# A change to a kernel

A Trainium2 kernel in Tile for eight cores. Each change is traced through the code before it is run; then its result is given, and at the end why.

## The inputs

From the reference program:

~~~python
kernel_name = 'mk_xattn_ffn_d1_seqx_r8_cacaa6'
~~~

The reference program's inputs, by name, type and shape, before any split over the cores:

~~~text
x: bfloat16 [128, 64, 128]
ctx_1024: bfloat16 [128, 64, 128]
L0_xattn_w: bfloat16 [1, 1, 128]
L0_xattn_u: bfloat16 [1, 1, 128]
L0_ffn_Ws1: bfloat16 [128, 512]
L0_ffn_bs1: bfloat16 [512]
L0_ffn_Ws2: bfloat16 [256, 128]
L0_ffn_bs2: bfloat16 [128]
L0_ffn_We1: bfloat16 [12, 128, 768]
L0_ffn_be1: bfloat16 [12, 768]
L0_ffn_We2: bfloat16 [12, 384, 128]
L0_ffn_be2: bfloat16 [12, 128]
L0_ffn_Wr: bfloat16 [128, 12]
L0_ffn_br: bfloat16 [12]
~~~

## The kernel

This version passes the check below.

~~~python
import concourse.tile as tile
from concourse import mybir, bass
from concourse.libnrt import PhysicalAddress, logical_to_physical_core_id
from concourse.replica_groups import get_dma_mask_from_physical
dt = mybir.dt
AF = mybir.ActivationFunctionType
OP = mybir.AluOpType
AX = mybir.AxisListType
F32, BF, FH = dt.float32, dt.bfloat16, dt.float16
E, CAP, TAU, LAST = 12, 256, 1.5, 2
def input_shard_spec():
    s = ("core_a", "core_b", "hbm")
    return {"x": (s, None, None), "ctx_1024": (s, None, None)}
def kernel(tc, ins, outs):
    nc = tc.nc
    V, A, T, G = nc.vector, nc.scalar, nc.tensor, nc.gpsimd
    out = outs[0]
    with (
        tc.tile_pool(name="sb", bufs=1) as sb,
        tc.tile_pool(name="wk", bufs=2) as wk,
        tc.tile_pool(name="pacc", bufs=1, space=bass.MemoryType.PSUM) as pacc,
        tc.tile_pool(name="ps", bufs=6, space=bass.MemoryType.PSUM) as ps,
    ):
        def bank(shape, dtype=F32):
            return ps.tile(shape, dtype, name="bk", tag="bk")
        c_sb = [sb.tile([128, 4, 128], BF, name="c_sb%d" % h) for h in range(2)]
        x_sb = [sb.tile([128, 4, 128], BF, name="x_sb%d" % h) for h in range(2)]
        tokv = lambda t: t.rearrange("b t d -> (b t) d").rearrange("(h p k) d -> h p k d", h=2, k=4)
        wu = sb.tile([128, 2], BF, name="wu")
        nc.scalar.dma_start(c_sb[1][:], tokv(ins["ctx_1024"])[1])
        A.preload_act_table_set("natural_log_exp_and_others")
        nc.sync.dma_start(c_sb[0][:], tokv(ins["ctx_1024"])[0])
        nc.sync.dma_start(wu[:, 0:1], ins["L0_xattn_w"].rearrange("a b c -> c (a b)"))
        nc.sync.dma_start(x_sb[0][:], tokv(ins["x"])[0])
        nc.sync.dma_start(wu[:, 1:2], ins["L0_xattn_u"].rearrange("a b c -> c (a b)"))
        nc.sync.dma_start(x_sb[1][:], tokv(ins["x"])[1])
        wr = sb.tile([128, E], BF, name="wr")
        nc.sync.dma_start(wr[:], ins["L0_ffn_Wr"][:])
        brow = sb.tile([128, 12], BF, name="brow")
        V.memset(brow[:], 0.0)
        nc.sync.dma_start(brow[0:1, :], ins["L0_ffn_br"][:].unsqueeze(0))
        ws1 = sb.tile([128, 512], BF, name="ws1")
        nc.sync.dma_start(ws1[:], ins["L0_ffn_Ws1"][:])
        ws2 = sb.tile([128, 2, 128], BF, name="ws2")
        nc.sync.dma_start(ws2[:], ins["L0_ffn_Ws2"].rearrange("(p c) d -> p c d", c=2))
        bs1 = sb.tile([128, 2, 2], BF, name="bs1")
        nc.sync.dma_start(bs1[:], ins["L0_ffn_bs1"].rearrange("(a p c) -> p a c", a=2, c=2))
        be1 = sb.tile([E, 768], BF, name="be1")
        nc.sync.dma_start(be1[:], ins["L0_ffn_be1"][:])
        b2 = sb.tile([13, 128], BF, name="b2")
        nc.sync.dma_start(b2[0:12, :], ins["L0_ffn_be2"][:])
        nc.sync.dma_start(b2[12:13, :], ins["L0_ffn_bs2"][:].unsqueeze(0))
        w1 = sb.tile([128, E, 768], BF, name="w1")
        w2 = sb.tile([128, E, 3, 128], BF, name="w2")
        for q in range(4):
            s = slice(3 * q, 3 * q + 3)
            nc.sync.dma_start(w1[:, s, :], ins["L0_ffn_We1"][s].rearrange("e d h -> d e h"))
            nc.sync.dma_start(w2[:, s], ins["L0_ffn_We2"][s].rearrange("e (p c) d -> p e c d", c=3))
        ones = sb.tile([128, 128], BF, name="ones")
        ident = sb.tile([128, 128], BF, name="ident")
        V.memset(ones[:], 1.0)
        G.affine_select(ident[:], ones[:], [[1, 128]], OP.is_equal, 0.0, base=0, channel_multiplier=-1)
        W = sb.tile([128, 9, 128], BF, name="W")
        G.tensor_copy(W[:, 3, :], ident[:])
        G.tensor_copy(W[:, 5, :], ident[:])
        onf = sb.tile([128, 256], F32, name="onf")
        V.memset(onf[:], 1.0)
        eps = sb.tile([128, 1], F32, name="eps")
        V.memset(eps[:], 1e-5)
        neg = sb.tile([128, 1], F32, name="neg")
        V.memset(neg[:], -1.0)
        idx = sb.tile([128, 208], dt.uint16, name="idx")
        V.memset(idx[:, 192:208], 0)
        c128 = sb.tile([128, 1], F32, name="c128")
        V.memset(c128[:], 128.0)
        U = sb.tile([128, 128], BF, name="U")
        G.affine_select(U[:], ones[:], [[1, 128]], OP.is_gt, 0.0, base=0, channel_multiplier=-1)
        Wd = sb.tile([128, 8, 13], BF, name="Wd")
        V.memset(Wd[:, :, 12:13], 1.0)
        io12 = sb.tile([128, E], F32, name="io12")
        G.iota(io12[:], [[1, E]], base=0, channel_multiplier=0, allow_small_or_imprecise_dtypes=True)
        vals = [sb.tile([128, 2, 8], FH, name="vals%d" % h) for h in range(2)]
        for h in range(2):
            G.iota(vals[h][:, 0, :], [[128, 4], [0, 2]], base=1 + 512 * h, channel_multiplier=1, allow_small_or_imprecise_dtypes=True)
        PE, ACT, DVE, POOL = mybir.EngineType.PE, mybir.EngineType.Activation, mybir.EngineType.DVE, mybir.EngineType.Pool
        io256 = sb.tile([128, 256, 8], FH, name="io256")
        R = sb.tile([128, 8, 8, 16], FH, name="R")
        iof = sb.tile([128, 640], FH, name="iof")
        flg = sb.tile([128, 2, 4, 2], BF, name="flg")
        late = sb.tile([1, 1], dt.int32, name="late")
        bsc = sb.tile([128, 2, 2], F32, name="bsc")
        def moreconst():
            G.iota(io256[:], [[1, 256], [0, 8]], base=0, channel_multiplier=0, allow_small_or_imprecise_dtypes=True)
            G.tensor_copy(R[:], ident[:].rearrange("p (m q) -> p m q", m=8).unsqueeze(2).to_broadcast([128, 8, 8, 16]))
            G.iota(iof[:], [[1, 640]], base=0, channel_multiplier=0, allow_small_or_imprecise_dtypes=True)
            G.tensor_copy(bsc[:], bs1[:])
        with tc.manual_schedule(engines={PE, ACT, DVE, POOL}):
            warm = bank([128, 512])
            ewp = sb.tile([128, 5], F32, name="ewp")
            dk = sb.tile([128, 256], F32, name="dk")
            acc = [pacc.tile([128, 4, 128], F32, name="acc%d" % h) for h in range(2)]
            S = [sb.tile([128, 4, 2, 128], BF, name="S%d" % h) for h in range(2)]
            FF = [sb.tile([128, 258], BF, name="FF%d" % h) for h in range(2)]
            GG = [sb.tile([128, 258], BF, name="GG%d" % h) for h in range(2)]
            xT = [sb.tile([128, 4, 128], BF, name="xT%d" % h) for h in range(2)]
            xTa = sb.tile([128, 8, 128], BF, name="xTa")
            t = {}
            def tl(name, h, shape, dtype=F32):
                t[name, h] = sb.tile(shape, dtype, name="%s_%d" % (name, h))
                return t[name, h]
            def turn(h):
                t["cT", h] = bank([128, 4, 128], BF)
                for b in range(4):
                    T.transpose(t["cT", h][:, b, :], c_sb[h][:, b, :], ident[:])
            def addx(h):
                T.matmul(acc[h][:], ident[:], x_sb[h][:], start=True, stop=False, skip_group_check=True)
            def ek(h):
                A.activation(S[h][:, :, 0, :], t["cT", h][:], AF.Exp)
            def pv(h):
                V.tensor_tensor(S[h][:, :, 1, :], t["cT", h][:], S[h][:, :, 0, :], OP.mult)
            def zs(h):
                z = t["z", h] = bank([128, 2, 256])
                for d in range(2):
                    for i in range(4):
                        b = 3 - i if d == 0 else i
                        T.matmul(z[:, d, :], W[:, b if d == 0 else 3 - b, :], S[h][:, b, :, :], start=(i == 0), stop=(i == 3))
            def scan(h):
                z = t["z", h]
                V.tensor_tensor_scan(FF[h][:, 1:257], dk[:], z[:, 0, :], 0.0, OP.mult, OP.add)
                V.tensor_tensor_scan(GG[h][:, 255::-1], dk[:], z[:, 1, ::-1], 0.0, OP.mult, OP.add)
                V.memset(FF[h][:, 0:256:16], 0.0)
            def edge(h):
                V.memset(GG[h][:, 16:258:16], 0.0)
            def stat(h, tag, src, bs):
                if ("st" + tag, h) not in t:
                    tl("st" + tag, h, [128, 4, 6])
                    tl("mv" + tag, h, [128, 4, 2])
                for b in bs:
                    V.bn_stats(t["st" + tag, h][:, b, :], src(b))
            def aggr(h, tag):
                for b in range(4):
                    V.bn_aggr(t["mv" + tag, h][:, b, :], t["st" + tag, h][:, b, :])
            def stats1(h, bs=range(4)):
                stat(h, "1", lambda b: x_sb[h][:, b, :], bs)
            def stats2(h, bs=range(4)):
                stat(h, "2", lambda b: t["xb", h][b // 2][:, b % 2, :], bs)
            def rstd(h, tag):
                rs = tl("rs" + tag, h, [128, 4])
                A.activation(rs[:], t["mv" + tag, h][:, :, 1], AF.Ln, bias=eps[:])
                A.activation(rs[:], rs[:], AF.Exp, scale=-0.5)
            def er(h):
                rs, mv = t["rs1", h], t["mv1", h]
                rn, mr = tl("rn", h, [128, 4]), tl("mr", h, [128, 4])
                tl("er", h, [128, 4, 128])
                G.tensor_scalar(rn[:], rs[:], -1.0, None, OP.mult)
                G.tensor_tensor(mr[:], mv[:, :, 0], rs[:], OP.mult)
            def er2(h, bs=range(4)):
                for b in bs:
                    A.activation(t["er", h][:, b, :], x_sb[h][:, b, :], AF.Exp, bias=t["mr", h][:, b:b + 1], scale=t["rn", h][:, b:b + 1])
            def loc(h, s):
                o = t["o%d" % s, h] = bank([128, 4, 128])
                for m in range(4):
                    T.matmul(o[:], S[h][:, m, s, :], W[:, 4 - m:8 - m, :], start=(m == 0), stop=False)
            def car(h, s):
                o = t["o%d" % s, h]
                T.matmul(o[:], FF[h][:, 128 * s:128 * s + 128], W[:, 5:9, :], start=False, stop=False)
                T.matmul(o[:], GG[h][:, 1 + 128 * s:129 + 128 * s], W[:, 0:4, :], start=False, stop=True)
            def den(h, bs=slice(0, 4)):
                if ("d2", h) not in t:
                    tl("d2", h, [128, 4, 128])
                    tl("res", h, [128, 4, 128], BF)
                V.scalar_tensor_tensor(t["d2", h][:, bs], t["er", h][:, bs], 1.0, t["o0", h][:, bs], OP.add, OP.mult)
            def inv(h, bs=slice(0, 4)):
                d2 = t["d2", h]
                A.activation(d2[:, bs], d2[:, bs], AF.Ln)
                A.activation(d2[:, bs], d2[:, bs], AF.Exp, scale=-1.0)
            def res(h, bs=slice(0, 4)):
                V.tensor_tensor(t["res", h][:, bs], t["o1", h][:, bs], t["d2", h][:, bs], OP.mult)
            hi, lo = slice(2, 4), slice(0, 2)
            def addx2(h):
                xb = t["xb", h] = [bank([128, 2, 128]), bank([128, 2, 128])]
                for i, bs in ((1, hi), (0, lo)):
                    T.matmul(xb[i][:], ident[:], x_sb[h][:, bs, :], start=True, stop=False)
            def add(h, bs):
                T.matmul(t["xb", h][bs.start // 2][:], ident[:], t["res", h][:, bs, :], start=False, stop=True)
            def addr(h):
                T.matmul(acc[h][:], ident[:], t["res", h][:], start=False, stop=False, skip_group_check=True)
            def shift(h):
                V.scalar_tensor_tensor(tl("nm", h, [128, 4])[:], t["mv2", h][:, :, 0], -1.0, t["rs2", h][:], OP.mult, OP.mult)
            def apply(h, eng, bs):
                rs, xb, nm = t["rs2", h], t["xb", h], t["nm", h]
                if ("xf", h) not in t:
                    tl("xf", h, [128, 4, 128], BF)
                    t["xp", h] = bank([128, 4, 128], BF)
                for b in bs:
                    xf, rb, nb = t["xf", h][:, b, :], rs[:, b:b + 1], nm[:, b:b + 1]
                    if eng is A:
                        A.activation(xf, xb[b // 2][:, b % 2, :], AF.Identity, bias=nb, scale=rb)
                    else:
                        V.tensor_scalar(xf, xb[b // 2][:, b % 2, :], rb, nb, OP.mult, OP.add)
            def turn2(h):
                for b in (2, 3, 0, 1):
                    T.transpose(t["xp", h][:, b, :], t["xf", h][:, b, :], ident[:])
            def evac(h):
                V.tensor_copy(xT[h][:], t["xp", h][:])
                G.tensor_copy(xTa[:, 4 * h:4 * h + 4, :], xT[h][:])
            def logit(h):
                lp = t["lp", h]
                for b in range(4):
                    T.matmul(lp[:, b, :], xT[h][:, b, :], wr[:], start=False, stop=(b == 3))
            def prelogit(h):
                t["lpb", h] = bank([128, 512])
                lp = t["lp", h] = t["lpb", h][:, 0:48].rearrange("p (b e) -> p b e", b=4)
                T.matmul(lp, ones[:], brow[:].unsqueeze(1).to_broadcast([128, 4, E]), start=True, stop=False)
            def top(h, bs=range(4)):
                if 0 in bs:
                    tl("m8", h, [128, 4, 8])
                for b in bs:
                    V.max(t["m8", h][:, b, :], t["lp", h][:, b, :])
            def where(h):
                mi = tl("mi", h, [128, 4, 8], dt.uint32)
                for b in range(4):
                    V.max_index(mi[:, b, :], t["m8", h][:, b, :], t["lp", h][:, b, :])
            def onehot(h):
                oh = tl("oh", h, [128, 4, 2, E], BF)
                V.tensor_tensor(oh[:], io12[:].unsqueeze(1).unsqueeze(1).to_broadcast([128, 4, 2, E]), t["mi", h][:, :, 0:2].unsqueeze(3).to_broadcast([128, 4, 2, E]), OP.is_equal)
            def mark(h):
                oh = t["oh", h]
                V.tensor_tensor(tl("mk", h, [128, 4, E], BF)[:], oh[:, :, 0], oh[:, :, 1], OP.add)
            def weights(h):
                m8 = t["m8", h]
                ed = tl("ed", h, [128, 4])
                G.tensor_tensor(ed[:], m8[:, :, 0], m8[:, :, 1], OP.subtract)
                A.activation(ed[:], ed[:], AF.Tanh, scale=0.5 / TAU)
                G.tensor_scalar(vals[h][:, 1, 0::2], ed[:], 0.5, 0.5, OP.mult, OP.add)
                G.tensor_scalar(vals[h][:, 1, 1::2], ed[:], -0.5, 0.5, OP.mult, OP.add)
            def precum():
                c1 = t["cum1"] = bank([128, 512])
                cum = t["cum", 1] = c1[:, 0:60].rearrange("p (b e) -> p b e", b=5)
                for b in range(4):
                    T.matmul(cum, ones[:], t["mk", 0][:, b:b + 1, :].to_broadcast([128, 5, E]), start=(b == 0), stop=False)
            def cumul(h):
                mk = t["mk", h]
                if h == 0:
                    t["cum", 0] = c0[:, 0:60].rearrange("p (b e) -> p b e", b=5)
                cum = t["cum", h]
                T.matmul(cum[:, 0:4, :], U[:], mk[:], start=(h == 0), stop=False)
                for k in (2, 1, 0):
                    n = 4 if h and k == 0 else 3 - k
                    T.matmul(cum[:, k + 1:k + 1 + n, :], ones[:], mk[:, k:k + 1, :].to_broadcast([128, n, E]), start=False, stop=(k == 0))
            def fill():
                sh = tl("sh", 1, [128, E], BF)
                A.activation(sh[:], t["cum", 1][:, 4, :], AF.Relu, bias=c128[:], scale=-1.0)
                T.matmul(t["cum", 1][:, 1:4, :], ident[:], sh[:].unsqueeze(1).to_broadcast([128, 3, E]), start=False, stop=True, skip_group_check=True)
            def payload(h):
                Bm = tl("Bm", h, [128, 2, 8, E], FH)
                G.tensor_tensor(Bm[:], t["oh", h][:].rearrange("p b k e -> p (b k) e").unsqueeze(1).to_broadcast([128, 2, 8, E]), vals[h][:].unsqueeze(3).to_broadcast([128, 2, 8, E]), OP.mult)
            wT = sb.tile([13, 8, 128], BF, name="wT")
            def gates(h):
                Bm = t["Bm", h]
                G.tensor_tensor(Wd[:, 4 * h:4 * h + 4, 0:12], Bm[:, 1, 0::2, :], Bm[:, 1, 1::2, :], OP.add)
            def turn3(to):
                for b in range(8):
                    T.transpose(to[:, b, :], Wd[:, b, :], ident[:])
            def place(h, step):
                if step == 0:
                    tmp = tl("tmp", h, [128, 4, 2, E])
                    V.tensor_tensor(tmp[:], t["cum", h][:, 0:4, :].unsqueeze(2).to_broadcast([128, 4, 2, E]), t["oh", h][:], OP.mult)
                    return
                qv = tl("qv", h, [128, 4, 2], FH)
                with nc.allow_low_precision("slot positions are integers below 2048"):
                    V.reduce_sum(qv[:], t["tmp", h][:], AX.X)
            def flag(h):
                if h == 0:
                    G.tensor_scalar(flg[:, 0, 0:3], t["qv", 0][:, 0:3], 128.0, None, OP.is_ge)
                    G.tensor_scalar(flg[:, 0, 3:4], t["qv", 0][:, 3:4], 256.0, None, OP.is_ge)
                else:
                    G.tensor_scalar(flg[:, 1], t["qv", 1][:], 256.0, None, OP.is_ge)
            def spread(h, part):
                lo = t["qv", h][:].rearrange("p b k -> p (b k)").unsqueeze(1)
                if part < 2:
                    if part == 0:
                        tl("am", h, [128, 128, 8], FH)
                    s = slice(4 * part, 4 * part + 4)
                    V.tensor_tensor(t["am", h][:, :, s], io256[:, 128 * h:128 * h + 128, 0:4], lo[:, :, s].to_broadcast([128, 128, 4]), OP.is_equal)
                else:
                    am2, o, j = tl("am2", h, [128, 128, 2], FH), 128 - 128 * h, 6 - 6 * h
                    V.tensor_tensor(am2[:], io256[:, o:o + 128, 0:2], lo[:, :, j:j + 2].to_broadcast([128, 128, 2]), OP.is_equal)
            def slots(h, part):
                if part < 2:
                    for j in range(4 * part, 4 * part + 4):
                        T.matmul(tp[:, h, :, :], t["am", h][:, :, j], t["Bm", h][:, :, j, :], start=(h + j == 0), stop=False, skip_group_check=True)
                else:
                    for j in range(2):
                        T.matmul(tp[:, 1 - h, :, :], t["am2", h][:, :, j], t["Bm", h][:, :, 6 - 6 * h + j, :], start=False, stop=(h == 1 and j == 1), skip_group_check=True)
            acts = [[sb.tile([128, 512], BF, name="acts%d%d" % (h, c)) for c in range(2)] for h in range(2)]
            def supg(h, c):
                t["pg", h, c] = bank([128, 512])
                T.matmul(t["pg", h, c][:], ws1[:, 256 + c:512:2], xT[h][:], start=True, stop=True)
            def supa(h, c):
                t["pa", h, c] = bank([128, 512])
                T.matmul(t["pa", h, c][:], ws1[:, c:256:2], xT[h][:], start=True, stop=True)
            def sup(h, c):
                supg(h, c)
                supa(h, c)
            def sact(h, c):
                gl = t["gls", h, c] = sb.tile([128, 512], BF, name="gls%d%d" % (h, c))
                A.activation(gl[:], t["pg", h, c][:], AF.Gelu, bias=bsc[:, 1, c:c + 1])
            def smul(h, c):
                V.scalar_tensor_tensor(acts[h][c][:], t["pa", h, c][:], bsc[:, 0, c:c + 1], t["gls", h, c][:], OP.add, OP.mult)
            def sdown(h):
                for b in range(4):
                    for c in range(2):
                        T.matmul(acc[h][:, b, :], acts[h][c][:, 128 * b:128 * b + 128], ws2[:, c, :], start=False, stop=False, skip_group_check=True)
            def bias2():
                for b in range(8):
                    T.matmul(acc[b // 4][:, b % 4, :], wT[:, b, :], b2[:], start=False, stop=False, skip_group_check=True)
            bcol = sb.tile([128, 72], F32, name="bcol")
            def bias(cols):
                for i in range(6):
                    o = (i // 3) * 384 + i % 3
                    T.matmul(cols[:, 12 * i:12 * i + 12], be1[:, o:o + 382:3], ident[0:E, 0:E], start=True, stop=True)
            def warmup(to, n, start=True):
                for _ in range(n):
                    T.matmul(to, ones[:], ones[:], start=start, stop=start, skip_group_check=not start)
            def ews(j, c, k):
                A.activation(ewp[:, j:j + 1], wu[:, c:c + 1], AF.Exp, scale=k)
            def diag(blk, j, eng=V):
                eng.tensor_scalar(W[:, blk, :], ident[:], ewp[:, j:j + 1], None, OP.mult)
            warmup(warm[:, 0:128], 18)
            turn(0)
            ews(0, 0, 1.0)
            ews(1, 0, 2.0)
            ek(0)
            ews(2, 0, 3.0)
            ews(3, 0, 4.0)
            diag(2, 0)
            diag(1, 1)
            turn(1)
            ek(1)
            ews(4, 1, 1.0)
            A.activation(dk[:], onf[:], AF.Copy, scale=ewp[:, 3:4])
            pv(0)
            diag(0, 2)
            stats1(0, (0, 1, 2))
            pv(1)
            stats1(0, (3,))
            aggr(0, "1")
            warmup(warm[:, 0:128], 8)
            zs(0)
            zs(1)
            diag(4, 4, G)
            G.tensor_copy(W[:, 6:9, :], W[:, 2::-1, :])
            rstd(0, "1")
            er(0)
            V.memset(dk[:, ::16], 0.0)
            stats1(1)
            aggr(1, "1")
            er2(0, (0, 1))
            rstd(1, "1")
            er(1)
            er2(0, (2, 3))
            er2(1)
            moreconst()
            loc(0, 0)
            scan(0)
            edge(0)
            loc(1, 0)
            scan(1)
            car(0, 0)
            den(0)
            edge(1)
            loc(0, 1)
            car(1, 0)
            den(1, hi)
            den(1, lo)
            inv(0)
            car(0, 1)
            res(0, hi)
            res(0, lo)
            inv(1)
            addx2(0)
            loc(1, 1)
            add(0, hi)
            add(0, lo)
            car(1, 1)
            stats2(0, (2, 3, 0, 1))
            aggr(0, "2")
            rstd(0, "2")
            res(1, hi)
            res(1, lo)
            shift(0)
            addx2(1)
            add(1, hi)
            add(1, lo)
            stats2(1, (2, 3, 0, 1))
            apply(0, A, (2, 3, 0))
            aggr(1, "2")
            rstd(1, "2")
            apply(0, V, (1,))
            addx(0)
            addx(1)
            addr(0)
            addr(1)
            turn2(0)
            prelogit(0)
            warmup(t["lpb", 0][:, 256:384], 8, False)
            shift(1)
            apply(1, A, (2, 3))
            apply(1, V, (0, 1))
            A.preload_act_table_set("gelu_and_others")
            evac(0)
            turn2(1)
            logit(0)
            prelogit(1)
            warmup(t["lpb", 1][:, 256:384], 5, False)
            evac(1)
            top(0)
            where(0)
            logit(1)
            sup(0, 0)
            c0 = t["cum0"] = bank([128, 512])
            warmup(c0[:, 256:384], 7)
            top(1, (0, 1))
            onehot(0)
            top(1, (2, 3))
            mark(0)
            where(1)
            weights(0)
            sact(0, 0)
            payload(0)
            cumul(0)
            precum()
            warmup(c0[:, 256:384], 5, False)
            onehot(1)
            mark(1)
            place(0, 0)
            place(0, 1)
            cumul(1)
            supg(0, 1)
            weights(1)
            payload(1)
            fill()
            supa(0, 1)
            sact(0, 1)
            tp4 = bank([128, 512])
            tp = tp4[:, 0:48].rearrange("p (a b e) -> p a b e", a=2, b=2)
            bias(tp4[:, 64:136])
            spread(0, 0)
            slots(0, 0)
            place(1, 0)
            spread(0, 2)
            slots(0, 2)
            place(1, 1)
            spread(0, 1)
            flag(0)
            gates(0)
            flag(1)
            gates(1)
            ip = bank([128, 512])
            supg(1, 0)
            slots(0, 1)
            sact(1, 0)
            spread(1, 0)
            slots(1, 0)
            spread(1, 2)
            slots(1, 2)
            warmup(ip[:, 256:384], 3)
            spread(1, 1)
            slots(1, 1)
            supa(1, 0)
            t16 = sb.tile([128, 2, E], FH, name="t16")
            A.activation(t16[:], tp[:, :, 0, :], AF.Relu, bias=neg[:])
            smul(0, 0)
            warmup(ip[:, 256:384], 4)
            for m in range(8):
                T.matmul(ip[:, 0:192].rearrange("p (e i m) -> p i e m", i=2, m=8)[:, :, :, m], R[:, m, :, :].rearrange("p a q -> p (a q)"), t16[:], start=True, stop=True)
            T.matmul(ip[:, 192:208], ones[:], flg[:].rearrange("p h b k -> p (h b k)"), start=True, stop=True)
            A.activation(idx[:, 0:192], ip[:, 0:192], AF.Copy)
            smul(0, 1)
            tk = sb.tile([128, 2, E], F32, name="tk")
            V.tensor_scalar(tk[:, 0, :], tp[:, 0, 0, :], -1.0, None, OP.add)
            V.tensor_scalar(tk[:, 1, :], tp[:, 1, 0, :], -385.0, None, OP.add)
            tw = sb.tile([128, 2, E], F32, name="tw")
            V.tensor_copy(tw[:], tp[:, :, 1, :])
            V.reduce_max(late[:], ip[0:1, 192:208], AX.X)
            V.tensor_copy(bcol[:], tp4[:, 64:136])
            sup(1, 1)
            sact(1, 1)
            smul(1, 0)
            smul(1, 1)
            wTp = bank([13, 8, 128], BF)
            turn3(wTp)
            A.activation(wT[:], wTp[:], AF.Copy)
            sdown(0)
            b1 = lambda i, e: bcol[:, 12 * i + e:12 * i + e + 1]
            xflat = xTa[:].rearrange("p b q -> p (b q)")
            def gather(e):
                xg = t["xg", e] = wk.tile([128, 258], BF, name="xg", bufs=5)
                G.indirect_copy(xg[:], xflat, idx[:, 16 * e:16 * e + 17], True)
            def up(e):
                xg = t["xg", e]
                act = t["act", e] = wk.tile([128, 3, CAP], BF, name="act", bufs=3)
                for c in range(3):
                    hp = bank([128, 2, CAP])
                    if e + c == 0:
                        warmup(hp[:, 0, 0:128], 1)
                    T.matmul(hp[:, 1, :], w1[:, e, 384 + c:768:3], xg[:, :CAP], start=True, stop=True)
                    T.matmul(hp[:, 0, :], w1[:, e, c:384:3], xg[:, :CAP], start=True, stop=True)
                    gl = wk.tile([128, CAP], BF, name="gl", bufs=4)
                    A.activation(gl[:], hp[:, 1, :], AF.Gelu, bias=b1(3 + c, e))
                    V.scalar_tensor_tensor(act[:, c, :], hp[:, 0, :], b1(c, e), gl[:], OP.add, OP.mult)
            def down(e):
                act = t["act", e]
                yp = bank([128, 2, 128])
                yw = t["yw", e] = wk.tile([128, 2, 128], BF, name="yw", bufs=3)
                for i in range(2):
                    for c in range(3):
                        T.matmul(yp[:, i, :], act[:, c, 128 * i:128 * i + 128], w2[:, e, c, :], start=(c == 0), stop=(c == 2))
                for i in range(2):
                    A.activation(yw[:, i, :], yp[:, i, :], AF.Copy, scale=tw[:, i, e:e + 1])
            def onto(e):
                for i in range(2):
                    cm = t["cm", e, i] = wk.tile([128, 640], BF, name="cm", bufs=6)
                    V.tensor_scalar(cm[:], iof[:], tk[:, i, e:e + 1], None, OP.is_equal)
            def combine(e):
                for i in range(2):
                    for b in range(5):
                        T.matmul(acc[(3 * i + b) // 4][:, (3 * i + b) % 4, :], t["cm", e, i][:, 128 * b:128 * b + 128], t["yw", e][:, i, :], start=False, stop=(e == E - 1 and i == 1), skip_group_check=True)
            def dense(e, h, wd, g, a):
                act = wk.tile([128, 3, 512], BF, name="dact", bufs=1)
                one = lambda ap, i: ap[:, bass.ds(e + i, 1)]
                flat = lambda ap: ap.rearrange("p a c -> p (a c)")
                src = xflat[:, 512 * h:512 * h + 512]
                for c in range(3):
                    T.matmul(g[:], flat(w1[:, bass.ds(e, 1), 384 + c:768:3]), src, start=True, stop=True)
                    T.matmul(a[:], flat(w1[:, bass.ds(e, 1), c:384:3]), src, start=True, stop=True)
                    gl = wk.tile([128, 512], BF, name="dgl", bufs=2)
                    A.activation(gl[:], g[:], AF.Gelu, bias=one(bcol, 12 * (3 + c)))
                    V.scalar_tensor_tensor(act[:, c, :], a[:], one(bcol, 12 * c), gl[:], OP.add, OP.mult)
                y = g[:].rearrange("p (b d) -> p b d", b=4)
                yw = wk.tile([128, 4, 128], BF, name="dyw", bufs=1)
                for b in range(4):
                    for c in range(3):
                        T.matmul(y[:, b, :], act[:, c, 128 * b:128 * b + 128], flat(w2[:, bass.ds(e, 1), c, :]), start=(c == 0), stop=(c == 2))
                for b in range(4):
                    A.activation(yw[:, b, :], y[:, b, :], AF.Copy, scale=one(wd, 12 * (4 * h + b)))
                T.matmul(acc[h][:], ident[:], yw[:], start=False, stop=False, skip_group_check=True)
            def overflow():
                some = nc.values_load(late[0:1, 0:1], min_val=0, max_val=1024)
                with tc.If(some > 0):
                    wd = sb.tile([128, 96], F32, name="wd")
                    md = sb.tile([128, 96], BF, name="md")
                    nd = sb.tile([1, E, 2], dt.int32, name="nd")
                    fd = sb.tile([1, 3, E], F32, name="fd")
                    lim = sb.tile([1, 2], dt.int32, name="lim")
                    dr = sb.tile([128, 2, 8, E], F32, name="dr")
                    pg, pa = bank([128, 512]), bank([128, 512])
                    cp = pg[:, 0:96].rearrange("p (e h b) -> p e h b", e=E, h=2)
                    for h in range(2):
                        V.tensor_tensor(dr[:, h], t["Bm", h][:, 1], flg[:, h].rearrange("p b k -> p (b k)").unsqueeze(2).to_broadcast([128, 8, E]), OP.mult)
                    V.tensor_tensor(wd[:].rearrange("p (h b e) -> p h b e", h=2, b=4), dr[:, :, 0:8:2], dr[:, :, 1:8:2], OP.add)
                    V.tensor_scalar(md[:], wd[:], 0.0, None, OP.is_gt)
                    T.matmul(cp, ones[:], md[:].rearrange("p (b e) -> p e b", b=8), start=True, stop=True)
                    V.reduce_sum(fd[:, 0, :], cp[0:1].rearrange("p e h b -> p e (h b)"), AX.X)
                    with nc.allow_low_precision("counts and expert numbers are small integers"):
                        V.reduce_sum(nd[:], cp[0:1], AX.X)
                        V.tensor_scalar(fd[:, 0, :], fd[:, 0, :], 0.0, None, OP.is_gt)
                        V.scalar_tensor_tensor(fd[:, 1, :], io12[0:1], 1.0, fd[:, 0, :], OP.add, OP.mult)
                        V.scalar_tensor_tensor(fd[:, 2, :], io12[0:1], -float(E), fd[:, 0, :], OP.add, OP.mult)
                        V.reduce_max(lim[:, 1:2], fd[:, 1, :], AX.X)
                        V.tensor_reduce(fd[:, 0, 0:1], fd[:, 2, :], AX.X, OP.min)
                        V.tensor_scalar(lim[:, 0:1], fd[:, 0, 0:1], float(E), None, OP.add)
                    first = nc.values_load(lim[0:1, 0:1], min_val=0, max_val=E - 1)
                    last = nc.values_load(lim[0:1, 1:2], min_val=0, max_val=E)
                    with tc.For_i(first, last, 1) as e:
                        for h in (1, 0):
                            n = nc.values_load(nd[0:1, bass.ds(e, 1), h], (PE, ACT, DVE), min_val=0, max_val=512)
                            with tc.If(n > 0):
                                dense(e, h, wd, pg, pa)
            def uph(e, i, cs=range(3)):
                rhs = t["xg", e][:, 128 * i:128 * i + 128]
                for c in cs:
                    hp = t["hp", e, i, c] = bank([128, 4, 128])
                    T.matmul(hp[:, 1], w1[:, e, 384 + c:768:3], rhs, start=True, stop=True)
                    T.matmul(hp[:, 0], w1[:, e, c:384:3], rhs, start=True, stop=True)
            def gelh(e, i):
                act = t["acth", e, i] = wk.tile([128, 3, 128], BF, name="acth", bufs=3)
                for c in range(3):
                    hp = t["hp", e, i, c]
                    gl = wk.tile([128, 128], BF, name="glh", bufs=4)
                    A.activation(gl[:], hp[:, 1], AF.Gelu, bias=b1(3 + c, e))
                    V.scalar_tensor_tensor(act[:, c, :], hp[:, 0], b1(c, e), gl[:], OP.add, OP.mult)
            def downh(e, i):
                act, yp = t["acth", e, i], t["hp", e, i, 2][:, 2]
                for c in range(3):
                    T.matmul(yp, act[:, c, :], w2[:, e, c, :], start=(c == 0), stop=(c == 2))
            def ywh(e, i, eng):
                yp = t["hp", e, i, 2][:, 2]
                yw = t["ywh", e, i] = wk.tile([128, 128], BF, name="ywh", bufs=3)
                if eng is A:
                    A.activation(yw[:], yp, AF.Copy, scale=tw[:, i, e:e + 1])
                else:
                    V.tensor_scalar(yw[:], yp, tw[:, i, e:e + 1], None, OP.mult)
            def ontoh(e, i):
                cm = t["cm", e, i] = wk.tile([128, 640], BF, name="cmh", bufs=2 * LAST)
                G.tensor_scalar(cm[:], iof[:], tk[:, i, e:e + 1], None, OP.is_equal)
            def combineh(e, i):
                for b in range(5):
                    k = 3 * i + b
                    T.matmul(acc[k // 4][:, k % 4, :], t["cm", e, i][:, 128 * b:128 * b + 128], t["ywh", e, i][:], start=False, stop=(e == E - 1 and i == (k > 2)), skip_group_check=True)
            ev = sb.tile([128, 8, 1024], BF, name="ev")
            o1, o2 = ev[:, 0, 0:384], ev[:, 0, 384:1024]
            FULL = E - LAST
            units = [(e, 2) for e in range(FULL)] + [(e, i) for i in range(2) for e in range(FULL, E)]
            gather(0)
            gather(1)
            overflow()
            assert LAST == 2
            a0, b0, a1, bb = units[FULL:]
            for s in range(FULL + 2):
                e, i = units[s]
                if i == 2:
                    up(e)
                else:
                    uph(e, i)
                    gelh(e, i)
                if s < E - 2:
                    gather(s + 2)
                if s == E - 3:
                    for u in units[FULL:]:
                        ontoh(*u)
                if s == 0:
                    sdown(1)
                if s == 1:
                    bias2()
                if 1 <= s <= FULL:
                    onto(s - 1)
                    down(s - 1)
                if s == FULL + 1:
                    downh(*a0)
                    ywh(*a0, A)
                if s >= 2:
                    combine(s - 2)
            uph(*a1)
            gelh(*a1)
            uph(*bb, (0, 1))
            downh(*b0)
            ywh(*b0, A)
            combineh(*a0)
            uph(*bb, (2,))
            gelh(*bb)
            combineh(*b0)
            A.activation(o1, acc[0][:, 0:3].rearrange("p b d -> p (b d)"), AF.Copy)
            downh(*a1)
            ywh(*a1, A)
            downh(*bb)
            ywh(*bb, V)
            combineh(*a1)
            combineh(*bb)
            V.tensor_copy(o2[:, 0:128], acc[0][:, 3])
            A.activation(o2[:, 128:640], acc[1][:].rearrange("p b d -> p (b d)"), AF.Copy)
        pace = sb.tile([128, 128], BF, name="pace")
        outv = out.rearrange("b t d -> (b t) d").rearrange("(r h p k) d -> p r h (k d)", r=8, h=2, p=128)
        part = (slice(0, 384), slice(384, 1024))
        shared = [ev[:, q, part[k]] for k in range(2) for q in range(1, 8)]
        with tc.collective(replica_groups=[list(range(8))], shared_outs=shared, sems=14) as cc:
            for arm in tc.SwitchCoreId([mybir.EngineType.Pool, mybir.EngineType.SP]):
                r = arm.logical % 8
                here = arm.pa.phys
                cores = [logical_to_physical_core_id(arm.logical - r + q, arm.node_id_4) for q in range(8)]
                if r == 0:
                    cc.wait_entry_barrier(synchronizes=shared)
                    inc = lambda q: bin(get_dma_mask_from_physical(cores[q], here)).count("1")
                    def put(rs, lo, hi, eng=nc.sync):
                        eng.dma_start(outv[:, rs, lo // 512, lo % 512:(hi - 1) % 512 + 1], ev[:, rs, lo:hi])
                    def got(k, *qs):
                        for q in qs:
                            cc.wait_inc(cc.sems[7 * k + q - 1], inc(q), acquire=[ev[:, q, part[k]]])
                    put(0, 0, 256)
                    got(0, 1)
                    put(1, 0, 256)
                    got(0, 2, 4)
                    put(slice(2, 5, 2), 0, 256)
                    got(0, 5, 6)
                    put(slice(5, 7), 0, 256)
                    put(0, 512, 1024, G)
                    got(0, 3, 7)
                    put(slice(3, 8, 4), 0, 256)
                    for q in (1, 4, 2, 5, 6, 3, 7):
                        got(1, q)
                        put(q, 512, 1024)
                        if q == 2:
                            put(slice(0, 3), 256, 512, G)
                        if q == 3:
                            put(slice(3, 7), 256, 512, G)
                    put(7, 256, 512)
                else:
                    to = PhysicalAddress.from_phys(cores[0], node_id=arm.node_id_4)
                    for sem, dst, src in ((r - 1, ev[:, r, part[0]], o1), (r + 6, ev[:, r, part[1]], o2)):
                        if r in (3, 5, 7) and sem > 6:
                            G.tensor_copy(pace[:], o2[:, 64:192])
                        cc.remote_dma(dst, src, remote_sem=cc.sems[sem],
                                      pid=to.pnc, routing_id=to.rid, dma_engine_mask=get_dma_mask_from_physical(here, cores[0]))
~~~

## The check

Each version is built for the chip and then run in the instruction-level simulator with its race detector on. The run must end, and the outputs must be finite and agree with the reference within bounds. A version can fail by a data race, a semaphore race, a deadlock, NaN or inf, wrong values, a read of memory that it has not written, or a refusal by the build. The simulator fills memory that was never written with NaN and refuses most reads of bytes that still belong to an earlier tile. Tile gives a tile its slot at its first write; tiles of one tag take their slots in the order in which the code first writes them, while other ready work may be reordered; a deadlock over slots is found when the kernel is built.

## Change 1, to the kernel above

~~~diff
--- before.py
+++ after.py
@@ -224,9 +224,6 @@
             def onehot(h):
                 oh = tl("oh", h, [128, 4, 2, E], BF)
                 V.tensor_tensor(oh[:], io12[:].unsqueeze(1).unsqueeze(1).to_broadcast([128, 4, 2, E]), t["mi", h][:, :, 0:2].unsqueeze(3).to_broadcast([128, 4, 2, E]), OP.is_equal)
-            def mark(h):
-                oh = t["oh", h]
-                V.tensor_tensor(tl("mk", h, [128, 4, E], BF)[:], oh[:, :, 0], oh[:, :, 1], OP.add)
             def weights(h):
                 m8 = t["m8", h]
                 ed = tl("ed", h, [128, 4])
@@ -237,17 +234,19 @@
             def precum():
                 c1 = t["cum1"] = bank([128, 512])
                 cum = t["cum", 1] = c1[:, 0:60].rearrange("p (b e) -> p b e", b=5)
-                for b in range(4):
-                    T.matmul(cum, ones[:], t["mk", 0][:, b:b + 1, :].to_broadcast([128, 5, E]), start=(b == 0), stop=False)
+                for i in range(8):
+                    T.matmul(cum, ones[:], t["oh", 0][:, i // 2, i % 2:i % 2 + 1, :].to_broadcast([128, 5, E]), start=(i == 0), stop=False)
             def cumul(h):
-                mk = t["mk", h]
+                oh = t["oh", h]
                 if h == 0:
                     t["cum", 0] = c0[:, 0:60].rearrange("p (b e) -> p b e", b=5)
                 cum = t["cum", h]
-                T.matmul(cum[:, 0:4, :], U[:], mk[:], start=(h == 0), stop=False)
-                for k in (2, 1, 0):
-                    n = 4 if h and k == 0 else 3 - k
-                    T.matmul(cum[:, k + 1:k + 1 + n, :], ones[:], mk[:, k:k + 1, :].to_broadcast([128, n, E]), start=False, stop=(k == 0))
+                for k in range(2):
+                    T.matmul(cum[:, 0:4, :], U[:], oh[:, :, k, :], start=(h + k == 0), stop=False)
+                for b in (2, 1, 0):
+                    n = 4 if h and b == 0 else 3 - b
+                    for k in range(2):
+                        T.matmul(cum[:, b + 1:b + 1 + n, :], ones[:], oh[:, b, k:k + 1, :].to_broadcast([128, n, E]), start=False, stop=(b == 0 and k == 1))
             def fill():
                 sh = tl("sh", 1, [128, E], BF)
                 A.activation(sh[:], t["cum", 1][:, 4, :], AF.Relu, bias=c128[:], scale=-1.0)
@@ -276,7 +275,7 @@
                     G.tensor_scalar(flg[:, 0, 3:4], t["qv", 0][:, 3:4], 256.0, None, OP.is_ge)
                 else:
                     G.tensor_scalar(flg[:, 1], t["qv", 1][:], 256.0, None, OP.is_ge)
-            def spread(h, part):
+            def spread(h, part, eng=V):
                 lo = t["qv", h][:].rearrange("p b k -> p (b k)").unsqueeze(1)
                 if part < 2:
                     if part == 0:
@@ -285,7 +284,7 @@
                     V.tensor_tensor(t["am", h][:, :, s], io256[:, 128 * h:128 * h + 128, 0:4], lo[:, :, s].to_broadcast([128, 128, 4]), OP.is_equal)
                 else:
                     am2, o, j = tl("am2", h, [128, 128, 2], FH), 128 - 128 * h, 6 - 6 * h
-                    V.tensor_tensor(am2[:], io256[:, o:o + 128, 0:2], lo[:, :, j:j + 2].to_broadcast([128, 128, 2]), OP.is_equal)
+                    eng.tensor_tensor(am2[:], io256[:, o:o + 128, 0:2], lo[:, :, j:j + 2].to_broadcast([128, 128, 2]), OP.is_equal)
             def slots(h, part):
                 if part < 2:
                     for j in range(4 * part, 4 * part + 4):
@@ -420,11 +419,10 @@
             logit(1)
             sup(0, 0)
             c0 = t["cum0"] = bank([128, 512])
-            warmup(c0[:, 256:384], 7)
+            warmup(c0[:, 256:384], 5)
             top(1, (0, 1))
             onehot(0)
             top(1, (2, 3))
-            mark(0)
             where(1)
             weights(0)
             sact(0, 0)
@@ -432,15 +430,15 @@
             cumul(0)
             precum()
             warmup(c0[:, 256:384], 5, False)
+            place(0, 0)
             onehot(1)
-            mark(1)
-            place(0, 0)
             place(0, 1)
             cumul(1)
             supg(0, 1)
+            fill()
             weights(1)
+            flag(0)
             payload(1)
-            fill()
             supa(0, 1)
             sact(0, 1)
             tp4 = bank([128, 512])
@@ -448,19 +446,18 @@
             bias(tp4[:, 64:136])
             spread(0, 0)
             slots(0, 0)
+            spread(0, 1)
             place(1, 0)
             spread(0, 2)
-            slots(0, 2)
             place(1, 1)
-            spread(0, 1)
-            flag(0)
-            gates(0)
-            flag(1)
-            gates(1)
             ip = bank([128, 512])
             supg(1, 0)
             slots(0, 1)
+            slots(0, 2)
             sact(1, 0)
+            flag(1)
+            gates(0)
+            gates(1)
             spread(1, 0)
             slots(1, 0)
             spread(1, 2)
@@ -472,7 +469,7 @@
             t16 = sb.tile([128, 2, E], FH, name="t16")
             A.activation(t16[:], tp[:, :, 0, :], AF.Relu, bias=neg[:])
             smul(0, 0)
-            warmup(ip[:, 256:384], 4)
+            warmup(ip[:, 256:384], 3)
             for m in range(8):
                 T.matmul(ip[:, 0:192].rearrange("p (e i m) -> p i e m", i=2, m=8)[:, :, :, m], R[:, m, :, :].rearrange("p a q -> p (a q)"), t16[:], start=True, stop=True)
             T.matmul(ip[:, 192:208], ones[:], flg[:].rearrange("p h b k -> p (h b k)"), start=True, stop=True)
~~~

### Trace

1. The diff, hunk by hunk.
   - `mark` is removed, and with it the tiles `mk_0` and `mk_1`.
   - `precum` runs 8 matmuls over `oh` of half 0 into bank `cum1`, where 4 over `mk` stood.
   - `cumul` runs 2 `U` matmuls and 3×2 `ones` matmuls over `oh`, into `cum0` or `cum1`.
   - `spread` takes `eng=V`, used only in the `am2` branch.
   - `warmup(c0…)` drops from 7 to 5; both `mark` calls go; `place(0, 0)` moves ahead of `onehot(1)`.
   - `fill()` moves ahead of `weights(1)`; `flag(0)` goes between `weights(1)` and `payload(1)`.
   - `spread(0, 1)` moves up, `slots(0, 2)` moves after `slots(0, 1)`, and `flag(1)`, `gates(0)`, `gates(1)` follow `sact(1, 0)`.
   - `warmup(ip…)` drops from 4 to 3.

2. Does anything still read `mk`? Its readers were `precum` and `cumul`, both rewritten. `overflow` uses `t["Bm", h]` and `flg`, and `place` and `payload` use `oh`. No stale key remains.

3. Values in `precum`. `i` = 0 gives `oh[:, 0, 0:1, :]`, `i` = 3 gives `oh[:, 1, 1:2, :]`, `i` = 7 gives `oh[:, 3, 1:2, :]`. Each is [128, 1, 12], broadcast to [128, 5, 12], which fits 60 columns. The eight cover each (block, choice) pair once. Since `mk` was `oh[:, :, 0] + oh[:, :, 1]`, the sum is identical, and 0/1 in BF is exact. `start=(i == 0)` opens the group over all 60 columns.

4. Values in `cumul`. For h=0: k=0 has `start` true (0+0), k=1 false. The rhs `oh[:, :, k, :]` is [128, 4, 12] with a block step of 24 elements, matching `cum[:, 0:4, :]`. Then b=2 has n=1 into block 3, b=1 has n=2 into 2..3, and b=0 has n=3 into 1..3, each for both k. For h=1, `h + k == 0` is never true, so the totals from `precum` survive, and b=0 has n=4 into 1..4. `stop` falls on b=0, k=1, the last matmul issued.

   Is a bit cleared mid-group? The Trainium skill's PSUM page says that a first-flag matmul clears bits over the whole bank. In `cum0` the only such matmul after the first warmup is k=0, and the later `warmup(c0…, 5, False)` has `start` false. In `cum1` it is only `i` = 0. No partial sum loses its bits.

5. Moved `place(0, 0)`. It reads `cum0`, `oh` 0 and writes `tmp_0`. On PE the producers are `cumul(0)`, and the bank is also touched by `precum`'s neighbour `warmup(c0…)`; all stand before it in the code, so Tile's same-bank ordering puts the read after them.
   Could DVE now block `onehot(1)` in a cycle? PE up to that warmup needs `oh` 0, `xT` and slots, none of which comes from `onehot(1)`. The wait only costs time. `cumul(1)` then waits for `onehot(1)`, which has no PE dependence beyond `logit(1)`.

6. Moved `fill`. ACT now runs: tanh of `weights(0)`, `sact(0, 0)`, the Relu on `cum[:, 4, :]`, the tanh of `weights(1)`. The Relu waits for `cumul(1)` on PE, which waits for `onehot(1)` on DVE. Does any of these wait for the tanh of `weights(1)`? That tanh feeds `vals[1]` on GpSimd, then `payload(1)`, then `slots(1, …)`, all later. PE's ident matmul of `fill` comes after `supg(0, 1)` and needs only `sh`. Block 4 is read after the last `stop`, and `place(1, 0)` reads blocks 0..3 after the ident matmul in code order. There is no cycle.

7. GpSimd order: `weights(1)`, `flag(0)`, `payload(1)`, `flag(1)`, `gates(0)`, `gates(1)`. `flag(0)` reads `qv` 0, written by `place(0, 1)`, which is above `cumul(1)`: the key exists and the bytes are written. `flag(1)` reads `qv` 1 from `place(1, 1)`, printed a few lines above. Does `place(1, 1)` wait on GpSimd? It needs `tmp` 1, hence `cum1` and `oh` 1; the DVE work ahead of it, `spread(0, 0)`, `spread(0, 1)`, `spread(0, 2)`, needs `qv` 0 and the early `io256`. None hangs on `flag` or `gates`. All operands are SBUF tiles, so the ban on GpSimd in PSUM is kept. `flg` is complete before the matmul into `ip[:, 192:208]`, and `Wd` before `turn3(wTp)`.

8. `spread` and `slots`. `spread(0, 0)` creates `am_0` and writes columns 0:4; `spread(0, 1)` writes 4:8; `slots(0, 1)` reads j=4..7 afterwards. `spread(0, 2)` writes `am2_0` with o=128, j=6, and `slots(0, 2)` follows it in the code. All call sites leave `eng` at `V`, so no operation changes engine.
   In `tp4`, j=0 of `slots(0, 0)` is still first of the `slots` matmuls and alone of them has `start`; it clears bits after `bias`, not data. Columns 64:136 are never written again. `slots(0, 2)` meets clear bits in `tp[:, 1]`, so it overwrites, and half 1 then adds. Swapping it with `slots(0, 1)`, which writes `tp[:, 0]`, leaves each sum unchanged.

9. Slots of tag `bk`, six banks. First writes keep their order: lp0, lp1, pg00, pa00, c0, c1, pg01, pa01, tp4, pg10, ip, pa10.
   - c1: lp0 was freed by `where(0)`; live are lp1, pg00, pa00, c0, c1, five.
   - pg01 makes six. pa01 takes lp1 (freed by `where(1)`), pg00 (freed by `sact(0, 0)`) or c0 (freed by `place(0, 0)`), all ahead in their queues.
   - tp4 and pg10: live pa00, c1, pg01, pa01, tp4, pg10 is six.
   - ip needs c1 or pg01: `sact(0, 1)` frees pg01, and `place(1, 0)` frees c1. `place(1, 0)` now sits behind `spread(0, 1)`, which waits on no PE work beyond `qv` 0.
   - pa10: pa00, pa01, tp4, pg10, ip, pa10, six, with c1 released. `smul(0, 0)` follows without being needed first.
   No slot waits on its own successor.

10. Warmup counts. Five into c0 with `start` and `stop` true, three into `ip[:, 256:384]` after `smul(0, 0)`: columns nobody reads, and each bank is still first written by a warmup.

11. Weighing. The sums are algebraically and exactly the same, every moved read follows its writer, and no queue cycle or slot cycle appears. The riskiest new access is `flag(0)` ahead of `payload(1)`, reading `qv_0`; `place(0, 1)`, printed before `cumul(1)`, closes it. The forecast is a pass.

Verdict before the run: it passes the check (chance of passing: 93 in 100).

### Result

The version passed the check.

## Why change 1 passed

A near version was refused by the build:

~~~text
AssertionError: tensor_tensor on nc.gpsimd: is_equal with in0 dt.float16, in1 dt.float16 and out dt.float16 has no Pool-engine datapath: with a floating-point out the Pool engine runs only pow, or add, subtract and mult on floating-point inputs (neuron-cc: NCC_IBIR766 "the Pool engine only supports pow/add/subtract/mult for float TensorTensor", or NCC_IXCG966 / NCC_IXCG083 when in0 is a 32- or 64-bit integer); use nc.vector.tensor_tensor
~~~

From that version to this one:

~~~diff
--- before.py
+++ after.py
@@ -456,5 +456,4 @@
             slots(0, 2)
             sact(1, 0)
-            spread(1, 2, G)
             flag(1)
             gates(0)
@@ -462,4 +461,5 @@
             spread(1, 0)
             slots(1, 0)
+            spread(1, 2)
             slots(1, 2)
             warmup(ip[:, 256:384], 3)
~~~

The easiest place to break is the new engine argument. The change turns `spread(h, part)` into `spread(h, part, eng=V)` and issues the `am2` compare through `eng.tensor_tensor(am2[:], …, OP.is_equal)`. The call `spread(1, 2)` passes no engine, so the compare stays on the Vector engine.

The near version wrote `spread(1, 2, G)` ahead of `flag(1)`. Its build stopped with "is_equal with in0 dt.float16, in1 dt.float16 and out dt.float16 has no Pool-engine datapath". Those types are the ones printed: `io256`, `qv` and `am2` are all `FH`. The rule comes from the message: with a floating-point output, a Pool `tensor_tensor` runs only pow, or add, subtract and mult on floating-point inputs. The Pool `tensor_tensor` calls in this kernel use `OP.mult`, `OP.subtract` or `OP.add`. The compares `flag` puts on Pool are `tensor_scalar` calls, which the message does not name.

The other risk is removing `mk`. Summing both choices of `oh` by matmul gives the same counts, with one `start` per group in `cum0` and `cum1`. In the reordered part, `place(0, 1)` still precedes `flag(0)`, and `place(1, 1)` precedes `flag(1)`.

The trace in hindsight. The forecast was right. Step 8 decided the case with "All call sites leave `eng` at `V`"; it did not ask whether Pool could run the float16 compare, and step 11 named `flag(0)` as the riskiest access instead. Recounting gives 8 matmuls in `precum`, 2 plus 6 in each `cumul`, and at most six live `bk` banks, as steps 3, 4 and 9 state. The pass settles for the build and the simulator the doubts about a slot cycle, the moved `fill` and the changed order of `slots(0, 2)`. It settles nothing about the chip.

To carry over. When a change adds an engine parameter to a helper, follow every call to the engine it actually passes, and check the operation with its operand types on that engine. Here a float16 `is_equal` `tensor_tensor` builds on the Vector engine and is refused on Pool.
